# A change to a kernel

A Trainium2 kernel in Tile for eight cores. Each change is traced through the code before it is run; then its result is given, and at the end why.

## The inputs

From the reference program:

~~~python
kernel_name = 'mk_xattn_ffn_d1_seqx_r8_701e8e'
~~~

The reference program's inputs, by name, type and shape, before any split over the cores:

~~~text
x: bfloat16 [4, 256, 256]
ctx_2048: bfloat16 [4, 256, 256]
mask_BxS2_ff1: bfloat16 [4, 256]
L0_xattn_Wq: bfloat16 [256, 256]
L0_xattn_bq: bfloat16 [256]
L0_xattn_Wk: bfloat16 [256, 256]
L0_xattn_bk: bfloat16 [256]
L0_xattn_Wv: bfloat16 [256, 256]
L0_xattn_bv: bfloat16 [256]
L0_xattn_Wqf: bfloat16 [64, 16]
L0_xattn_Wkf: bfloat16 [64, 16]
L0_xattn_Wo: bfloat16 [256, 256]
L0_xattn_bo: bfloat16 [256]
L0_ffn_gate_w: bfloat16 [256, 8]
L0_ffn_w1: bfloat16 [8, 256, 1024]
L0_ffn_b1: bfloat16 [8, 1024]
L0_ffn_w2: bfloat16 [8, 1024, 256]
L0_ffn_b2: bfloat16 [8, 256]
L0_ffn_wd: bfloat16 [8, 256, 32]
L0_ffn_wu: bfloat16 [8, 32, 256]
L0_ffn_sw1: bfloat16 [256, 1024]
L0_ffn_sb1: bfloat16 [1024]
L0_ffn_sw2: bfloat16 [1024, 256]
L0_ffn_sb2: bfloat16 [256]
L0_ffn_swd: bfloat16 [256, 32]
L0_ffn_swu: bfloat16 [32, 256]
~~~

## The kernel

This version passes the check below.

~~~python
import numpy as np
import ml_dtypes
from concourse import mybir
from concourse.masks import make_identity
F32 = mybir.dt.float32
BF = mybir.dt.bfloat16
ALU = mybir.AluOpType
ACT = mybir.ActivationFunctionType
ALL = ("core_a", "core_b", "hbm")
PAIR = ("core_a", "core_b")
GROUPS = [list(range(8))]
CAP = 160
NS = 2 * CAP
NA = 128
NB = NS - NA
def input_shard_spec():
    spec = {
        "x": (PAIR, "hbm", None),
        "ctx_2048": (PAIR, None, None),
        "mask_BxS2_ff1": (PAIR, None),
    }
    for n in ("w1", "w2", "wd", "wu"):
        spec["L0_ffn_" + n] = (ALL, None, None)
    for n in ("b1", "b2"):
        spec["L0_ffn_" + n] = (ALL, None)
    return spec
def _const_b():
    p = np.arange(128)
    center = np.concatenate([np.eye(256) - 1.0 / 256, np.zeros((256, 1)), np.full((256, 1), 1.0 / 256)], axis=1)
    tri = (p[:, None] <= p[None, :]).astype(np.float64)
    slot = np.where(np.arange(NS) < CAP, np.arange(NS) + 1, CAP - 1 - np.arange(NS))
    iota = np.broadcast_to(slot[None, :], (128, NS))
    ipart = np.stack([slot[0:128], slot[128:256], np.tile(slot[256:320], 2)], axis=1)
    eps = np.zeros((128, 8, 17))
    hi = float(np.float32(1e-8).astype(ml_dtypes.bfloat16))
    eps[0, :, 16] = hi
    eps[1, :, 16] = 1e-8 - hi
    vcol = np.zeros((128, 1))
    root = float(np.sqrt(256 * 1e-5))
    vcol[0] = float(np.float32(root).astype(ml_dtypes.bfloat16))
    vcol[1] = root - vcol[0]
    return np.concatenate([center[0:128], center[128:256], tri, iota, eps.reshape(128, 136), ipart, vcol], axis=1).astype(ml_dtypes.bfloat16)
def kernel(tc, ins, outs):
    nc = tc.nc
    W = {k.replace("L0_xattn_", "").replace("L0_ffn_", ""): v for k, v in ins.items()}
    cb_d = nc.inline_tensor(_const_b(), name="cst_b")
    with tc.sbuf_pool(name="sb", bufs=1) as sb, tc.psum_pool(name="psp", bufs=8) as pp:
        def T(shape, dt, name):
            return sb.tile(shape, dt, name=name)
        comm = dict(
            every=T([128, 8, 256], BF, "every"),
            oh=T([128, 8, 2], BF, "oh"),
            sown=T([128, 8, 1], F32, "sown"),
            yA=T([128, 8, 256], BF, "yAall"),
            yB=T([128, 8, 256], BF, "yBall"),
            yC=T([128, 9, 256], BF, "yCall"),
            ofull=T([128, 8, 256], BF, "ofull"),
        )
        ET = mybir.EngineType
        warm = T([128, 512], BF, "warm")
        nc.vector.memset(warm[:], 0.0)
        ident = T([128, 128], BF, "ident")
        eps = T([128, 1], F32, "eps")
        nc.gpsimd.memset(eps[:], 1e-5)
        scr = T([128, 2], F32, "scr")
        nc.scalar.activation(out=scr[:, 0:1], in_=eps[:], func=ACT.Sqrt)
        with (
            tc.collective(replica_groups=GROUPS, shared_outs=[v[:] for v in comm.values()], sems=14) as cc,
            tc.manual_schedule(engines={ET.PE, ET.Activation, ET.DVE, ET.Pool, ET.SP}),
        ):
            _body(tc, nc, ins, outs[0], W, cb_d, sb, pp, T, comm, cc, warm, eps, scr, ident)
def _body(tc, nc, ins, out, W, cb_d, sb, pp, T, comm, cc, warm, eps, scr, ident):
    every, oh, sown = comm["every"], comm["oh"], comm["sown"]
    yAall, yBall, yCall, ofull = comm["yA"], comm["yB"], comm["yC"], comm["ofull"]
    PE, DVE, SC, PL = nc.tensor, nc.vector, nc.scalar, nc.gpsimd
    def ps(name, dt=F32):
        return pp.tile([128, 512 if dt == F32 else 1024], dt, tag="ps", name=name)
    def bcast(sem, dst, src, **kw):
        cc.remote_dma_broadcast_einops(dst[:], src[:], remote_sem=cc.sems[sem], **kw)
        cc.wait_inc(cc.sems[sem], 16, acquire=[dst[:]])
    AG = dict(repeat="R p f -> S p R f")
    A2A = dict(rearrange="R p S f -> S p R f")
    cb = T([128, 516 + 128 + NS + 140], BF, "cb")
    ctx = T([128, 2, 256], BF, "ctx")
    x = T([128, 256], BF, "x")
    wk = T([128, 2, 256], BF, "wk")
    wq = T([128, 2, 256], BF, "wq")
    wv = T([128, 2, 256], BF, "wv")
    wo = T([128, 2, 256], BF, "wo")
    wf = T([64, 2, 16], BF, "wf")
    bk = T([128, 2], BF, "bk")
    bq = T([128, 2], BF, "bq")
    boc = T([128, 2], BF, "boc")
    msk = T([128, 2], BF, "msk")
    gw = T([128, 2, 8], BF, "gw")
    w1 = T([128, 2, 1024], BF, "w1")
    w2 = T([128, 8, 256], BF, "w2")
    b1 = T([128, 8], BF, "b1")
    b1z = T([128, 1024], BF, "b1z")
    sw1 = T([128, 2, 1024], BF, "sw1")
    sw2 = T([128, 8, 256], BF, "sw2")
    sb1 = T([128, 8], BF, "sb1")
    bvz = T([128, 256], BF, "bvz")
    wd = T([128, 2, 128], BF, "wd")
    wu = T([128, 256], BF, "wu")
    swd = T([128, 2, 128], BF, "swd")
    swu = T([128, 256], BF, "swu")
    Z = T([128, 2, 8, 128], BF, "Z")
    def two(a):
        return a.rearrange("(t p) d -> p t d", p=128)
    def half(a, w):
        return a[128 * w:128 * w + 128].rearrange("(t p) -> p t", p=64)
    def col(a):
        return a.rearrange("(t p) -> p t", p=128)
    ones3 = T([128, 192], BF, "ones3")
    ones = ones3[:, 0:128]
    make_identity(nc, ident[:])
    DVE.memset(Z[:], 0.0)
    DVE.memset(bvz[:], 0.0)
    hd = T([128, NS], BF, "hd")
    hsd = T([128, 128], BF, "hsd")
    for t in (b1z, swd, wd, swu, wu):
        DVE.memset(t[:], 0.0)
    DVE.memset(ones3[:], 1.0)
    ebase = T([128, 8], F32, "ebase")
    DVE.memset(ebase[:], float(np.e))
    for o, i in (
        (ctx[:], two(ins["ctx_2048"][0, :, :])),
        (wk[:], two(W["Wk"][:, :])),
        (wf[:, 0, :], W["Wkf"][:, :]),
        (wf[:, 1, :], W["Wqf"][:, :]),
        (x[:], ins["x"][0, :, :]),
        (wv[:], two(W["Wv"][:, :])),
        (wq[:], two(W["Wq"][:, :])),
        (cb[:], cb_d[:, :]),
        (wo[:], two(W["Wo"][:, :])),
        (bvz[0:1, :], W["bv"][:].unsqueeze(0)),
        (sw1[:], two(W["sw1"][:, :])),
    ):
        nc.sync.dma_start(out=o, in_=i)
    for o, i in (
        (bk[:], col(W["bk"][:])),
        (msk[:], col(ins["mask_BxS2_ff1"][0, :])),
        (bq[0:64], half(W["bq"], 0)),
        (bq[64:128], half(W["bq"], 1)),
        (boc[:], col(W["bo"][:])),
        (gw[:], two(W["gate_w"][:, :])),
    ):
        PL.dma_start(out=o, in_=i)
    msk32 = T([128, 2], F32, "msk32")
    PL.tensor_copy(out=msk32[:], in_=msk[:])
    vext = T([128, 2, 16, 17], BF, "vext")
    PL.tensor_copy(out=vext[:, :, :, 16], in_=msk[:].unsqueeze(2).to_broadcast([128, 2, 16]))
    id32 = T([128, 128], F32, "id32")
    sp = T([128, 16, 8], BF, "sp")
    PL.tensor_copy(out=id32[:], in_=ident[:])
    PL.memset(sp[:], 0.0)
    for t in (hd, hsd):
        PL.memset(t[:], 0.0)
        PL.memset(t[32:33, :], 1.0)
    for o, i in (
        (b1z[0:1, :], W["b1"][0, :].unsqueeze(0)),
        (sb1[:], col(W["sb1"][:])),
        (swd[:, :, 0:32], two(W["swd"][:, :])),
        (w1[:], two(W["w1"][0, :, :])),
        (wd[:, :, 0:32], two(W["wd"][0, :, :])),
        (b1[:], col(W["b1"][0, :])),
        (w2[:], two(W["w2"][0, :, :])),
        (wu[0:32, :], W["wu"][0, :, :]),
        (wu[32:33, :], W["b2"][0, :].unsqueeze(0)),
        (sw2[:], two(W["sw2"][:, :])),
        (swu[0:32, :], W["swu"][:, :]),
        (swu[32:33, :], W["sb2"][:].unsqueeze(0)),
    ):
        nc.sync.dma_start(out=o, in_=i)
    def fill(n, cols=512):
        wm = ps("warm_ps")
        for _ in range(n):
            PE.matmul(wm[:, 0:cols], lhsT=warm[:, 0:128], rhs=warm[:, 0:cols], start=True, stop=True)
    fill(4)
    cen = [cb[:, 0:258], cb[:, 258:516]]
    tri = cb[:, 516:644]
    iota = cb[:, 644:644 + NS]
    epsr = cb[:, 644 + NS:780 + NS]
    vcol = cb[:, 783 + NS:784 + NS]
    ipart = cb[:, 780 + NS:783 + NS]
    def zfill(k, cp):
        zf = Z[0:64, k].rearrange("p a b -> p (a b)")
        diag = zf[:, 0:1008].rearrange("p (a b) -> p a b", b=144)[:, :, 0:16]
        cp(out=diag, in_=wf[:, k, :].unsqueeze(1).to_broadcast([64, 7, 16]))
        cp(out=Z[0:64, k, 7, 112:128], in_=wf[:, k, :])
    def bd_mm(k):
        t = ps("bd_ps", BF)
        for h in range(8):
            c = (h % 4) * 128 + (h // 4) * 64 if k else h * 64
            PE.matmul(t[:, c:c + 64], lhsT=Z[:, k, h, :], rhs=ident[:, 0:64], is_transpose=True, start=True, stop=True)
        return t
    def relu(o, i, eng):
        if eng is SC:
            SC.activation(out=o, in_=i, func=ACT.Relu)
        else:
            DVE.tensor_scalar(out=o, in0=i, scalar1=0.0, scalar2=None, op0=ALU.max)
    def bias(o, i, b, eng):
        if eng is SC:
            SC.activation(out=o, in_=i, func=ACT.Identity, bias=b)
        else:
            DVE.tensor_scalar(out=o, in0=i, scalar1=b, scalar2=None, op0=ALU.add)
    def tp(w, name, heads=True):
        t = ps("tp_" + name, BF)
        for a in range(2):
            for b in range(2):
                o = t[:, b * 256:(b + 1) * 256]
                o = o.rearrange("p (t w x) -> p w t x", t=2, w=2)[:, a] if heads else o[:, a * 128:(a + 1) * 128]
                PE.transpose(o, w[:, a, b * 128:(b + 1) * 128], ident[:])
        return t
    def tpe(t, name):
        o = T([128, 2, 256], BF, "T_" + name)
        DVE.tensor_copy(out=o[:], in_=t[:, 0:512].rearrange("p (a b) -> p a b", a=2))
        return o
    zfill(0, SC.copy)
    tp_ctx = tp(ctx, "ctx", False)
    ctxT = tpe(tp_ctx, "ctx")
    tp_wk = tp(wk, "wk", False)
    wkT = T([128, 2, 256], BF, "T_wk")
    for o in range(2):
        DVE.tensor_copy(out=wkT[:, :, o * 128:o * 128 + 128], in_=tp_wk[:, 0:512].rearrange("p (a b) -> p a b", a=2)[:, :, o * 128:o * 128 + 128])
    zfill(1, SC.copy)
    bd0_ps = bd_mm(0)
    bdk = T([128, 512], BF, "bd0")
    SC.copy(out=bdk[:], in_=bd0_ps[:, 0:512])
    mv1 = T([128, 2], F32, "ln1_mv")
    st1 = T([128, 6], F32, "ln1_st")
    DVE.bn_stats(out=st1[:], in_=x[:])
    DVE.bn_aggr(out=mv1[:], in_=st1[:])
    kT = T([128, 2, 256], BF, "kT")
    for o in range(2):
        t = ps("kt")
        for i in range(2):
            PE.matmul(t[:, 0:256], lhsT=wkT[:, i, o * 128:(o + 1) * 128], rhs=ctxT[:, i, :], start=i == 0, stop=i == 1)
        bias(kT[:, o, :], t[:, 0:256], bk[:, o:o + 1], DVE if o else SC)
    sd1 = T([128, 1], F32, "ln1_sd")
    rs1 = T([128, 1], F32, "ln1_rs")
    SC.activation(out=sd1[:], in_=mv1[:, 1:2], func=ACT.Sqrt, bias=eps[:])
    tp_wv = tp(wv, "wv", False)
    DVE.reciprocal(out=rs1[:], in_=sd1[:])
    xn = T([128, 256], BF, "xn")
    DVE.tensor_scalar(out=xn[:], in0=x[:], scalar1=mv1[:, 0:1], scalar2=rs1[:], op0=ALU.subtract, op1=ALU.mult)
    wvT = tpe(tp_wv, "wv")
    kp = T([128, 2, 1024], BF, "kp")
    def keyfeat(n, g, eng):
        t = ps("kp_ps")
        PE.matmul(t[:, 0:512], lhsT=kT[:, g, n * 128:(n + 1) * 128], rhs=bdk[:], start=True, stop=True)
        relu(kp[:, n].rearrange("p (j w f) -> p w j f", w=2, f=64)[:, g], t[:].rearrange("p (j f) -> p j f", f=64), eng)
    keyfeat(0, 0, SC)
    keyfeat(1, 0, DVE)
    keyfeat(0, 1, SC)
    keyfeat(1, 1, SC)
    bd1_ps = bd_mm(1)
    tp_xn = ps("tp_xn", BF)
    for i in range(2):
        PE.transpose(tp_xn[:, i * 128:(i + 1) * 128], xn[:, i * 128:(i + 1) * 128], ident[:])
    tp_wq = tp(wq, "wq")
    xnT = T([128, 2, 128], BF, "T_xn")
    DVE.tensor_copy(out=xnT[:], in_=tp_xn[:, 0:256].rearrange("p (a b) -> p a b", a=2))
    wqT = tpe(tp_wq, "wq")
    for n in range(2):
        t = ps("v_ps")
        o = t[:, 0:256]
        PE.matmul(o, lhsT=ones, rhs=bvz[:], start=True, stop=False)
        for i in range(2):
            PE.matmul(o, lhsT=ctxT[:, i, n * 128:(n + 1) * 128], rhs=wvT[:, i, :], start=False, stop=i == 1)
        vo, vi = vext[:, n, :, 0:16].rearrange("p (j w) c -> p w j c", w=2), o.rearrange("p (w j c) -> p w j c", w=2, c=16)
        if n:
            DVE.tensor_scalar(out=vo, in0=vi, scalar1=msk[:, n:n + 1], scalar2=None, op0=ALU.mult)
        else:
            SC.activation(out=vo, in_=vi, func=ACT.Copy, scale=msk32[:, n:n + 1])
    bdq = T([128, 512], BF, "bd1")
    DVE.tensor_copy(out=bdq[:], in_=bd1_ps[:, 0:512])
    qT = T([128, 2, 128], BF, "qT")
    for o in range(2):
        t = ps("qt")
        for i in range(2):
            PE.matmul(t[:, 0:128], lhsT=wqT[:, i, o * 128:(o + 1) * 128], rhs=xnT[:, i, :], start=i == 0, stop=i == 1)
        bias(qT[:, o, :], t[:, 0:128], bq[:, o:o + 1], SC)
    qp = T([128, 8, 128], BF, "qp")
    def queryfeat(lo, hi, eng):
        t = ps("qp_ps")
        for p in range(lo, hi):
            PE.matmul(t[:, (p - lo) * 128:(p - lo + 1) * 128], lhsT=bdq[:, (p % 4) * 128:(p % 4 + 1) * 128], rhs=qT[:, p // 4, :], start=True, stop=True)
        relu(qp[:, lo:hi, :], t[:, 0:128 * (hi - lo)].rearrange("p (a b) -> p a b", b=128), eng)
    kv = [ps("kv0"), ps("kv1")]
    kvhi = T([128, 2, 136], BF, "kvhi")
    kvlo = T([128, 2, 136], BF, "kvlo")
    for b in range(2):
        for j in range(4):
            p = b * 4 + j
            for n in range(2):
                PE.matmul(kv[b][:, j * 34:(j + 1) * 34], lhsT=kp[:, n, p * 128:(p + 1) * 128], rhs=vext[:, n, 2 * p:2 * p + 2, :].rearrange("p a b -> p (a b)"), start=n == 0, stop=n == 1)
    for b in range(2):
        DVE.tensor_copy(out=kvhi[:, b, :], in_=kv[b][:, 0:136])
    for b in range(2):
        DVE.tensor_tensor(out=kvlo[:, b, :], in0=kv[b][:, 0:136], in1=kvhi[:, b, :], op=ALU.subtract)
    queryfeat(0, 4, SC)
    queryfeat(4, 6, DVE)
    queryfeat(6, 8, SC)
    t = ps("tp_xT", BF)
    for i in range(2):
        PE.transpose(t[:, i * 128:(i + 1) * 128], x[:, i * 128:(i + 1) * 128], ident[:])
    xT = T([128, 2, 128], BF, "T_xT")
    DVE.tensor_copy(out=xT[:], in_=t[:, 0:256].rearrange("p (a b) -> p a b", a=2))
    gwc_ps = ps("gwc_ps")
    for i in range(2):
        for o in range(2):
            PE.matmul(gwc_ps[:, i * 8:(i + 1) * 8], lhsT=cen[o][:, i * 128:(i + 1) * 128], rhs=gw[:, o, :], start=o == 0, stop=o == 1)
    gwhl = T([128, 2, 16], BF, "gwhl")
    gwv = gwc_ps[:, 0:16].rearrange("p (a b) -> p a b", a=2)
    woT = T([128, 2, 258], BF, "woTc")
    for g in range(2):
        t = ps("wo_ps")
        for o in range(2):
            PE.matmul(t[:, 0:258], lhsT=wo[:, o, g * 128:(g + 1) * 128], rhs=cen[o], start=o == 0, stop=o == 1)
        SC.copy(out=woT[:, g, :], in_=t[:, 0:258])
    DVE.tensor_copy(out=gwhl[:, :, 0:8], in_=gwv)
    DVE.tensor_tensor(out=gwhl[:, :, 8:16], in0=gwv, in1=gwhl[:, :, 0:8], op=ALU.subtract)
    nm = [ps("num_ps0"), ps("num_ps1")]
    for t in nm:
        PE.matmul(t[:, 0:136], lhsT=ones, rhs=epsr, start=True, stop=False)
    for kvx in (kvhi, kvlo):
        for b in range(2):
            for j in range(4):
                for hh in range(2):
                    p = b * 4 + j
                    rows = slice(64 * hh, 64 * hh + 64)
                    PE.matmul(nm[hh][:, p * 17:p * 17 + 17], lhsT=qp[rows, p, :], rhs=kvx[rows, b, j * 34 + hh * 17:j * 34 + hh * 17 + 17], start=False, stop=p == 7 and kvx is kvlo)
    g2_ps = ps("g2_ps")
    for i in range(2):
        for k in range(2):
            for o in range(2):
                PE.matmul(g2_ps[:, i * 8:(i + 1) * 8], lhsT=wo[:, o, i * 128:(i + 1) * 128], rhs=gwhl[:, o, k * 8:(k + 1) * 8], start=k + o == 0, stop=k + o == 2)
    g2 = T([128, 16], F32, "g2")
    SC.copy(out=g2[:], in_=g2_ps[:, 0:16])
    lg_ps = ps("lg_ps")
    x1_ps = ps("x1_ps")
    for i in range(2):
        PE.matmul(x1_ps[:, 0:258], lhsT=xT[:, i, :], rhs=cen[i], start=i == 0, stop=False)
        PE.matmul(x1_ps[:, 0:258], lhsT=boc[:, i:i + 1].to_broadcast([128, 128]), rhs=cen[i], start=False, stop=False)
    PE.matmul(x1_ps[:, 256:257], lhsT=ones, rhs=vcol, start=False, stop=False)
    def lg_early():
        for i in range(2):
            for k in range(2):
                PE.matmul(lg_ps[:, 0:8], lhsT=xT[:, i, :], rhs=gwhl[:, i, k * 8:(k + 1) * 8], start=i + k == 0, stop=False)
                PE.matmul(lg_ps[:, 0:8], lhsT=boc[:, i:i + 1].to_broadcast([128, 128]), rhs=gwhl[:, i, k * 8:(k + 1) * 8], start=False, stop=False)
    rden = T([128, 2, 8], F32, "rden")
    attn = T([128, 256], F32, "attn")
    attnv = attn[:].rearrange("p (h j c) -> p h j c", h=2, c=16)
    attnT = T([128, 2, 128], BF, "attnT")
    attnT32 = T([128, 2, 128], F32, "attnT32")
    for hh in range(2):
        nv = nm[hh][:, 0:136].rearrange("p (h c) -> p h c", c=17)
        DVE.reciprocal(out=rden[:, hh, :], in_=nv[:, :, 16])
    for hh in range(2):
        nv = nm[hh][:, 0:136].rearrange("p (h c) -> p h c", c=17)
        DVE.tensor_tensor(out=attnv[:, hh], in0=nv[:, :, 0:16], in1=rden[:, hh, :].unsqueeze(2).to_broadcast([128, 8, 16]), op=ALU.mult)
    at = []
    for g in range(2):
        t = ps("at_ps")
        PE.transpose(t[:, 0:128], attn[:, g * 128:(g + 1) * 128], id32[:])
        at.append(t)
    SC.copy(out=attnT[:, 0, :], in_=at[0][:, 0:128])
    DVE.tensor_copy(out=attnT[:, 1, :], in_=at[1][:, 0:128])
    SC.copy(out=attnT32[:, 0, :], in_=at[0][:, 0:128])
    DVE.tensor_copy(out=attnT32[:, 1, :], in_=at[1][:, 0:128])
    lg_early()
    for g in range(2):
        PE.matmul(x1_ps[:, 0:258], lhsT=attnT[:, g, :], rhs=woT[:, g, :], start=False, stop=g == 1)
    for i in range(2):
        PE.matmul(lg_ps[:, 0:8], lhsT=attnT32[:, i, :], rhs=g2[:, i * 8:(i + 1) * 8], start=False, stop=i == 1)
    sq = T([128, 257], BF, "sq")
    ssq = T([128, 1], F32, "ssq")
    SC.activation(out=sq[:], in_=x1_ps[:, 0:257], func=ACT.Square, accum_out=ssq[:])
    sd2 = T([128, 1], F32, "sd2")
    SC.activation(out=sd2[:], in_=ssq[:], func=ACT.Sqrt, scale=1.0 / 256)
    rs2 = T([128, 1], F32, "rs2")
    mx = T([128, 8], F32, "mx")
    DVE.max(out=mx[:], in_=lg_ps[:, 0:8])
    pay = T([128, 8, 2], BF, "pay")
    xn2 = T([128, 256], BF, "xn2")
    mcol = T([128, 1], F32, "mcol")
    DVE.tensor_copy(out=mcol[:], in_=x1_ps[:, 257:258])
    DVE.reciprocal(out=rs2[:], in_=sd2[:])
    DVE.tensor_tensor(out=pay[:], in0=lg_ps[:, 0:8].unsqueeze(2).to_broadcast([128, 8, 2]), in1=mx[:, 0:2].unsqueeze(1).to_broadcast([128, 8, 2]), op=ALU.is_equal)
    bcast(0, oh, pay, **A2A)
    SC.activation(out=xn2[:], in_=x1_ps[:, 0:256], func=ACT.Copy, scale=rs2[:])
    x1 = T([128, 256], F32, "x1")
    SC.activation(out=x1[:], in_=x1_ps[:, 0:256], func=ACT.Identity, bias=mcol[:])
    for f in range(2):
        cols = slice(f * 128, f * 128 + 128)
        cc.remote_dma_broadcast_einops(every[:, :, cols], xn2[:, cols], remote_sem=cc.sems[1 + 6 * f], **AG)
        cc.wait_inc(cc.sems[1 + 6 * f], 16, acquire=[every[:, :, cols]])
    SC.activation(out=scr[:, 1:2], in_=sd2[:], func=ACT.Gelu)
    dl = T([128, 8], F32, "dl")
    DVE.tensor_scalar(out=dl[:], in0=lg_ps[:, 0:8], scalar1=mx[:, 0:1], scalar2=rs2[:], op0=ALU.subtract, op1=ALU.mult)
    ex = T([128, 8], F32, "ex")
    PL.tensor_tensor(out=ex[:], in0=ebase[:], in1=dl[:], op=ALU.pow)
    GR = [(0, NA, 4), (NA, NB, 2)]
    hps = {}
    def prefill(gi, q):
        o, n, grp = GR[gi]
        t = hps[gi, q] = ps("h_ps")
        for j in range(grp):
            i = q * grp + j
            PE.matmul(t[:, j * n:(j + 1) * n], lhsT=b1z[:, i * 128:(i + 1) * 128], rhs=ones3[:, 0:n], start=j == 0, stop=False)
    prefill(0, 0)
    prefill(0, 1)
    fill(1)
    tp_xn2 = ps("tp_xn2", BF)
    xn2T = T([128, 2, 128], BF, "T_xn2")
    for i in range(2):
        PE.transpose(tp_xn2[:, i * 128:(i + 1) * 128], xn2[:, i * 128:(i + 1) * 128], ident[:])
    DVE.tensor_copy(out=xn2T[:], in_=tp_xn2[:, 0:256].rearrange("p (a b) -> p a b", a=2))
    fill(1, 256)
    hs = T([128, 8, 128], BF, "hs")
    hs_ps = {}
    def up_mm(q, js):
        if q not in hs_ps:
            hs_ps[q] = ps("hs_ps")
        for c in range(2):
            for j in js:
                i = q * 4 + j
                PE.matmul(hs_ps[q][:, j * 128:(j + 1) * 128], lhsT=sw1[:, c, i * 128:(i + 1) * 128], rhs=xn2T[:, c, :], start=c + j == 0, stop=c + j == 4)
    def up_act(q):
        for j in range(4):
            i = q * 4 + j
            SC.activation(out=hs[:, i, :], in_=hs_ps[q][:, j * 128:(j + 1) * 128], func=ACT.Gelu, bias=sb1[:, i:i + 1])
    cum_ps = ps("cum_ps")
    ohf = oh[:].rearrange("p r k -> p (r k)")
    PE.matmul(cum_ps[:, 0:16], lhsT=tri, rhs=ohf, start=True, stop=False)
    for d in range(1, 8):
        PE.matmul(cum_ps[:, 2 * d:16], lhsT=ones, rhs=ohf[:, 0:16 - 2 * d], start=False, stop=d == 7)
    cumv = cum_ps[:, 0:16].rearrange("p (r k) -> p r k", k=2)
    wc = T([128, 8, 2], F32, "wcum")
    DVE.tensor_tensor(out=wc[:], in0=cumv, in1=oh[:], op=ALU.mult)
    s2 = T([128, 8, 1], F32, "s2")
    DVE.tensor_tensor(out=s2[:, :, 0], in0=wc[:, :, 0], in1=wc[:, :, 1], op=ALU.subtract)
    bcast(2, sown, s2, **A2A)
    up_mm(0, range(4))
    up_act(0)
    up_mm(1, range(4))
    up_act(1)
    PM = T([128, 8, NS], BF, "PM")
    xd = T([128, 2, NS], BF, "xd")
    sx = T([128, 1], F32, "sx")
    rsx = T([128, 1], F32, "rsx")
    for r in range(8):
        DVE.tensor_scalar(out=PM[:, r, :], in0=iota, scalar1=s2[:, r, :], scalar2=None, op0=ALU.is_equal)
        if r == 3:
            DVE.reduce_sum(out=sx[:], in_=ex[:], axis=mybir.AxisListType.X)
        if r == 4:
            DVE.reciprocal(out=rsx[:], in_=sx[:])
        if r == 5:
            DVE.tensor_scalar(out=sp[:, 1, :], in0=ex[:], scalar1=rsx[:], scalar2=None, op0=ALU.mult)
    DVE.tensor_copy(out=sp[:, 0, :], in_=sown[:, :, 0])
    xd_ps = [ps("xd_ps0"), ps("xd_ps1")]
    def dispatch(f, rs):
        for r in rs:
            PE.matmul(xd_ps[f][:, 0:NS], lhsT=every[:, r, f * 128:(f + 1) * 128], rhs=PM[:, r, :], start=r == 0, stop=r == 7)
    hsd_ps = ps("hsd_ps")
    for c in range(2):
        PE.matmul(hsd_ps[:, 0:128], lhsT=swd[:, c, :], rhs=xn2T[:, c, :], start=c == 0, stop=c == 1)
    SC.activation(out=hsd[0:32, :], in_=hsd_ps[0:32, 0:128], func=ACT.Gelu)
    dispatch(0, range(4))
    dispatch(1, range(2))
    dispatch(0, range(4, 6))
    dispatch(1, range(2, 3))
    dispatch(0, range(6, 7))
    sp_ps = ps("sp_ps", BF)
    spT = T([16, 128], BF, "spT")
    PE.transpose(sp_ps[:, 0:128], sp[:].rearrange("p k e -> p (k e)"), ident[:])
    dispatch(0, range(7, 8))
    dispatch(1, range(3, 4))
    dispatch(1, range(4, 8))
    spb = T([128, 2, 8, 128], BF, "spb")
    SC.copy(out=xd[:, 0, :], in_=xd_ps[0][:, 0:NS])
    DVE.tensor_copy(out=spT[:], in_=sp_ps[0:16, 0:128])
    sp_d = nc.dram_tensor("sp_scratch", [16, 128], BF)
    nc.sync.dma_start(out=sp_d[:, :], in_=spT[:])
    nc.sync.dma_start(out=spb[:].rearrange("p k e t -> p (k e t)"), in_=sp_d[:, :].rearrange("k t -> (k t)").unsqueeze(0).to_broadcast([128, 2048]))
    DVE.tensor_copy(out=xd[:, 1, :], in_=xd_ps[1][:, 0:NS])
    base = T([128, 256], F32, "base")
    def shared_down():
        sh_ps = ps("sh_ps")
        for i in range(8):
            PE.matmul(sh_ps[:, 0:256], lhsT=hs[:, i, :], rhs=sw2[:, i, :], start=i == 0, stop=False)
        PE.matmul(sh_ps[:, 0:256], lhsT=hsd[:], rhs=swu[:], start=False, stop=True)
        DVE.scalar_tensor_tensor(out=base[:], in0=sh_ps[:, 0:256], scalar=0.2, in1=x1[:], op0=ALU.mult, op1=ALU.add)
    PT = []
    for k in range(3):
        d = T([128, 8 if k < 2 else 4, 128], BF, "PT%d" % k)
        PT.append(d)
    spbv = spb[:].rearrange("p k (e two) t -> p k two e t", two=2)
    def retmat(k):
        if k < 2:
            DVE.scalar_tensor_tensor(out=PT[k][:], in0=spb[:, 0], scalar=ipart[:, k:k + 1], in1=spb[:, 1], op0=ALU.is_equal, op1=ALU.mult)
            return
        for w in range(2):
            h = slice(64 * w, 64 * w + 64)
            DVE.scalar_tensor_tensor(out=PT[k][h], in0=spbv[h, 0, w], scalar=ipart[h, k:k + 1], in1=spbv[h, 1, w], op0=ALU.is_equal, op1=ALU.mult)
    hsb = [T([128, 8, NA], BF, "hA"), T([128, 8, NB], BF, "hB")]
    def up_half(gi, q, c):
        o, n, grp = GR[gi]
        for j in range(grp):
            i = q * grp + j
            PE.matmul(hps[gi, q][:, j * n:(j + 1) * n], lhsT=w1[:, c, i * 128:(i + 1) * 128], rhs=xd[:, c, o:o + n], start=False, stop=j == grp - 1 and c == 1)
        if c:
            SC.activation(out=hsb[gi][:, q * grp:(q + 1) * grp, :], in_=hps[gi, q][:, 0:grp * n].rearrange("p (a b) -> p a b", a=grp), func=ACT.Gelu)
    def up(gi, q):
        o, n, grp = GR[gi]
        t = ps("h_ps")
        for j in range(grp):
            i = q * grp + j
            for c in range(2):
                PE.matmul(t[:, j * n:(j + 1) * n], lhsT=w1[:, c, i * 128:(i + 1) * 128], rhs=xd[:, c, o:o + n], start=c == 0, stop=c == 1)
        for j in range(grp):
            i = q * grp + j
            SC.activation(out=hsb[gi][:, i, :], in_=t[:, j * n:(j + 1) * n], func=ACT.Gelu, bias=b1[:, i:i + 1])
    def down(name):
        gi = int(name != "A")
        if name == "C":
            t = ps("y_ps")
            for i in range(4):
                for w in range(2):
                    PE.matmul(t[64 * w:64 * w + 64, 0:256], lhsT=hsb[1][:, 4 * w + i, 128:192], rhs=w2[:, 4 * w + i, :], start=i == 0, stop=i == 3 and w == 1)
            PE.matmul(t[0:64, 0:256], lhsT=hd[:, 256:320], rhs=wu[:], start=False, stop=True)
            ya = T([128, 256], F32, "yCa")
            y = T([128, 256], BF, "yC")
            SC.copy(out=ya[64:128, :], in_=t[0:64, 0:256])
            DVE.tensor_tensor(out=y[64:128, :], in0=t[64:128, 0:256], in1=ya[64:128, :], op=ALU.add)
            ys[name] = y[64:128, :]
            return
        so = lo = 0
        t = ps("y_ps")
        PE.matmul(t[:, 0:256], lhsT=hd[:, GR[gi][0] + so:GR[gi][0] + so + 128], rhs=wu[:], start=True, stop=False)
        for i in range(8):
            PE.matmul(t[:, 0:256], lhsT=hsb[gi][:, i, so:so + 128], rhs=w2[:, i, :], start=False, stop=i == 7)
        y = T([128, 256], BF, "y" + name)
        if name == "A":
            for f in range(2):
                DVE.tensor_copy(out=y[:, f * 128:f * 128 + 128], in_=t[:, f * 128:f * 128 + 128])
        else:
            SC.copy(out=y[lo:128, :], in_=t[lo:128, 0:256])
        ys[name] = y[lo:128, :]
    ys = {}
    def send():
        for arm in tc.SwitchCoreId([mybir.EngineType.Pool], n=128):
            odd = arm.logical % 2
            for k, (dst, whole, src) in enumerate((
                (yAall[:, :, 0:128], yAall[:, :, 0:128], ys["A"][:, 0:128]),
                (yAall[:, :, 128:256], yAall[:, :, 128:256], ys["A"][:, 128:256]),
                (yBall[:], yBall[:], ys["B"]),
                (yCall[64 * odd:64 * odd + 64, 1 - odd:9 - odd, :], yCall[:], ys["C"]),
            )):
                sem = cc.sems[(3, 12, 4, 5)[k]]
                cc.remote_dma_broadcast_einops(dst, src, remote_sem=sem, **AG)
                cc.wait_inc(sem, 16, acquire=[whole])
    for c in range(2):
        for q in range(2):
            up_half(0, q, c)
    hd_ps = ps("hd_ps")
    for c in range(2):
        PE.matmul(hd_ps[:, 0:NS], lhsT=wd[:, c, :], rhs=xd[:, c, :], start=c == 0, stop=c == 1)
    SC.activation(out=hd[0:32, :], in_=hd_ps[0:32, 0:NS], func=ACT.Gelu)
    for q in range(3):
        up(1, q)
    down("A")
    up(1, 3)
    retmat(0)
    retmat(1)
    down("B")
    down("C")
    retmat(2)
    shared_down()
    send()
    c_ps = [ps("c_ps0"), ps("c_ps1")]
    fin = T([128, 256], BF, "fin")
    srcs = (yAall[:], yBall[:], yCall[:, 1:9:2, :])
    for f, k in ((0, 0), (1, 0), (0, 1), (0, 2), (1, 1), (1, 2)):
        cols = slice(f * 128, f * 128 + 128)
        for e in range(4 if k == 2 else 8):
            PE.matmul(c_ps[f][:, 0:128], lhsT=PT[k][:, e, :], rhs=srcs[k][:, e, cols], start=k + e == 0, stop=k == 2 and e == 3)
        if k == 2:
            DVE.tensor_tensor(out=fin[:, cols], in0=c_ps[f][:, 0:128], in1=base[:, cols], op=ALU.add)
    cc.remote_dma_broadcast_einops(ofull[:, :, 0:128], fin[:, 0:128], remote_sem=cc.sems[13], **AG)
    cc.wait_inc(cc.sems[13], 16, acquire=[ofull[:, :, 0:128]])
    ov = out[:, :, :].flatten().rearrange("(r p f) -> p r f", r=8, p=128)
    lo = 0
    for f, n in enumerate((36, 36, 36, 20)):
        rows = slice(lo, lo + n)
        lo += n
        cc.remote_dma_broadcast_einops(ofull[rows, :, 128:256], fin[rows, 128:256], remote_sem=cc.sems[8 + f], **AG)
        cc.wait_inc(cc.sems[8 + f], 16, acquire=[ofull[rows, :, 128:256]])
        nc.sync.dma_start(out=ov[rows], in_=ofull[rows])
~~~

## The check

Each version is built for the chip and then run in the instruction-level simulator with its race detector on. The run must end, and the outputs must be finite and agree with the reference within bounds. A version can fail by a data race, a semaphore race, a deadlock, NaN or inf, wrong values, a read of memory that it has not written, or a refusal by the build. The simulator fills memory that was never written with NaN and refuses most reads of bytes that still belong to an earlier tile. Tile gives a tile its slot at its first write; tiles of one tag take their slots in the order in which the code first writes them, while other ready work may be reordered; a deadlock over slots is found when the kernel is built. The race detector takes semaphore waits and drains, with what follows from them, as order. Queue order serves between TensorE's matmuls and transposes, except in the row-tile case below; on another engine it does not order a compute instruction's write after an earlier compute instruction's read, whatever the distance. It also counts as data races, when nothing orders them, two engines on one PSUM bank and 32-partition quadrant, reads included; two matmuls from different row tiles of one tiling mode into one bank and quadrant; and two Pool instructions in which different Q7 cores both read or both write the same 16 partitions, the cores being counted from each operand's start partition. A wait on an engine's compute instruction covers its earlier compute instructions. Most reads of SBUF or PSUM bytes last written under another tensor's name are refused, padding included.

## Change 1, to the kernel above

~~~diff
--- before.py
+++ after.py
@@ -2,6 +2,7 @@
 import ml_dtypes
 from concourse import mybir
 from concourse.masks import make_identity
+from concourse.replica_groups import get_cc_xor_peer_info
 F32 = mybir.dt.float32
 BF = mybir.dt.bfloat16
 ALU = mybir.AluOpType
@@ -589,13 +590,17 @@
             PE.matmul(c_ps[f][:, 0:128], lhsT=PT[k][:, e, :], rhs=srcs[k][:, e, cols], start=k + e == 0, stop=k == 2 and e == 3)
         if k == 2:
             DVE.tensor_tensor(out=fin[:, cols], in0=c_ps[f][:, 0:128], in1=base[:, cols], op=ALU.add)
-    cc.remote_dma_broadcast_einops(ofull[:, :, 0:128], fin[:, 0:128], remote_sem=cc.sems[13], **AG)
-    cc.wait_inc(cc.sems[13], 16, acquire=[ofull[:, :, 0:128]])
+    PIECES = [(0, 36), (36, 36), (72, 36), (108, 20)]
+    parts = [(slice(0, 128), slice(0, 128), 13)] + [(slice(lo, lo + n), slice(128, 256), 8 + j) for j, (lo, n) in enumerate(PIECES)]
+    for arm in tc.SwitchCoreId([mybir.EngineType.Pool], n=128):
+        rank = arm.logical % 8
+        node = arm.logical // 128
+        to0 = [get_cc_xor_peer_info((arm.logical % 128) ^ rank ^ r, r, node_id_4=node) for r in range(8)]
+        for rows, cols, sem in parts:
+            me = to0[rank]
+            cc.remote_dma(ofull[rows, rank, cols], fin[rows, cols], remote_sem=cc.sems[sem], pid=me.peer_pid, routing_id=me.peer_routing_id, dma_engine_mask=me.peer_dma_mask)
+            if rank == 0:
+                cc.wait_inc(cc.sems[sem], sum(t.peer_dma_mask.bit_count() for t in to0), acquire=[ofull[rows, :, cols]])
     ov = out[:, :, :].flatten().rearrange("(r p f) -> p r f", r=8, p=128)
-    lo = 0
-    for f, n in enumerate((36, 36, 36, 20)):
-        rows = slice(lo, lo + n)
-        lo += n
-        cc.remote_dma_broadcast_einops(ofull[rows, :, 128:256], fin[rows, 128:256], remote_sem=cc.sems[8 + f], **AG)
-        cc.wait_inc(cc.sems[8 + f], 16, acquire=[ofull[rows, :, 128:256]])
-        nc.sync.dma_start(out=ov[rows], in_=ofull[rows])
+    for lo, n in PIECES:
+        nc.sync.dma_start(out=ov[lo:lo + n], in_=ofull[lo:lo + n])
~~~

### Trace

**Step 1. The hunks.**
- Import hunk: adds `get_cc_xor_peer_info`, a build-time helper. It touches no memory.
- Final hunk, removed: the broadcasts of `fin` into `ofull` on sems 13 and 8..11, each with `wait_inc(..., 16)` on every core.
- Final hunk, added: a Pool `SwitchCoreId` with 128 arms. In each arm five `cc.remote_dma` copies go from `fin[rows, cols]` to `ofull[rows, rank, cols]`. Waits on sems 13, 8, 9, 10, 11 stand under `if rank == 0`.
- Store hunk: four `nc.sync.dma_start` copies from `ofull[lo:lo + n]` to `ov`, now after the switch and outside any arm.
- No pool tag, PSUM bank or tile shape changes.

**Step 2. Piece indices.** `PIECES` gives rows 0..36, 36..72, 72..108 and 108..128, and 36+36+36+20 = 128. `parts` has the half 0..128 × 0..128 on sem 13, then the four pieces × 128..256 on sems 8, 9, 10, 11. These are the sems and rows of the removed loop. `sems=14` allows indices 0..13. Sems 3, 12, 4, 5 belong to `send()`, sems 0 and 2 to the `bcast` calls, and 1 and 7 to the `every` halves. There is no overlap.

**Step 3. Shapes.** For the first part `fin[0:128, 0:128]` is [128,128], and `ofull[0:128, rank, 0:128]` is [128,128] once the integer index drops its dimension. For the last part both sides are [20,128]. Both tiles are BF, so there is no cast. Both tiles are SBUF, so DMA may reach them. The shapes hold.

**Step 4. Peer arithmetic.** For arm 5, rank = 5 and `(5 % 128) ^ 5 ^ r` = r, so `to0[r]` describes core r with xor distance r, whose peer is core 0. `me = to0[5]` aims core 5 at core 0. For arm 13, rank = 5, `13 ^ 5 ^ r` = 8 ^ r, so the target is core 8, the first core of that group. For arm 0, `to0[0]` is xor 0, a copy to itself. `node` is 0 in every arm. Every sender of a group therefore targets only its rank 0.

**Step 5. Counts at rank 0.** Question: can rank 0's wait be met too early or never? Each sem receives one DMA from each of 8 ranks. The wait asks for the sum of the eight `peer_dma_mask.bit_count()` values. If each DMA engine in the mask posts one increment, the total matches exactly. The DMA page of the Trainium skill has each participating engine's last descriptor post a +1 that lands after its data. Whether `cc.remote_dma` uses the full mask for a 36-row piece is not in the printed lines. The expression is at least consistent with the helper's own mask, and all eight contributions are required, so no subset meets the wait. No fault is shown here.

**Step 6. Source readiness.** Does Pool send `fin` before it is written? `fin[:, 0:128]` is written by DVE `tensor_tensor` at (0, 2), and `fin[:, 128:256]` at (1, 2), both before the switch in program order. The arms read the same tile under its own name, so Tile's dependency tracking covers the read. Within an arm the first part waits only for columns 0..128 by need; at worst the switch waits for both. That costs time only.

**Step 7. Rank 0's stores.** On rank 0, `wait_inc` acquires `ofull[rows, :, cols]` for each of five parts, which together cover all 128 rows × 8 × 256. The four stores read `ofull[0:36]`, `[36:72]`, `[72:108]`, `[108:128]`. Slots 0..7 of dimension 1 are written by ranks 0..7. Rank 0's output is complete.

**Step 8. The other ranks' stores.** Question: who writes `ofull` on cores 1 to 7? The stores

`nc.sync.dma_start(out=ov[lo:lo + n], in_=ofull[lo:lo + n])`

stand outside the switch and carry no rank condition, so core 1 issues all four.
- Core 1's arm runs `cc.remote_dma(ofull[rows, rank, cols], fin[rows, cols], ..., pid=me.peer_pid, ...)`. With `me = to0[1]` the bytes land in core 0's `ofull[:, 1, :]`.
- No core has core 1 as its target, by step 4: all five parts use `to0[rank]`.
- A search for another writer finds `ofull=T([128, 8, 256], BF, "ofull")`, the entry in `shared_outs`, and the line that binds the local name. There is no memset, copy or DMA into it. The removed broadcasts with `AG` were its only writers.

Middle trip, core 4: the same, destination core 0's slot 4. Last trip, core 7: the same, slot 7. So on seven cores of eight all 128 × 2048 elements of `ofull` are unwritten when SP copies them to `out`.

**Step 9. Does anything hold that copy back or make it harmless?** Non-zero ranks have no wait on sems 8..11 or 13, so nothing blocks; there is no hang either, since nothing waits for increments that never come. `sb` has `bufs=1` and `ofull` has its own name, so the printed lines give the bytes no earlier tile to belong to. Memory never written is filled with NaN, so core 1's `ov[0:36]` is NaN in every column, and so on to row 128.

**Step 10. Are those outputs examined?** The passing kernel delivers the full result on all eight cores, and `out` has the full shape `r=8, p=128` on each. The printed lines contain no rule that only rank 0's copy counts. If only rank 0 were compared and the DMA read were not inspected, the version would come out right. That is the open point.

**Step 11. Neighbours.** On Pool the switch follows `send()` and its waits. Rank 0's arm holds five more instructions than the others, and how the join accounts for that is the builder's matter; the Trainium skill does not say. No new Pool compute shares partitions, and no PSUM is touched.

**Step 12. Weighing.** Indices, shapes, peers and counts close. What remains is certain on every schedule: ranks 1..7 store an `ofull` that nobody fills. It should surface as NaN in their outputs, or, named by cause, as a read of unwritten memory. Since unwritten memory is filled with NaN rather than refused, NaN is the likelier form. The remaining chance of passing rests on only rank 0 being checked.

Verdict before the run: it produces NaN or inf (chance of passing: 36 in 100).

### Result

The version read memory that it had not written, or went out of bounds.

~~~text
concourse.bass_interp.WorkerFailure: Worker process crashed during simulation: 2 (exit code 1), 3 (exit code 1), 4 (exit code 1), 5 (exit code 1), 6 (exit code 1), 7 (exit code 1)
Worker 2 raised RuntimeError: Attempt to read data for sbuf tensor ofull_106 (id: 12) accessed memory that's uninitialized
(The other workers' errors are in this exception's `raised`, and on stderr.)
~~~

## Why change 1 failed

Another version passed the same check. Against the failing version:

~~~diff
--- before.py
+++ after.py
@@ -159,6 +159,7 @@
     for t in (hd, hsd):
         PL.memset(t[:], 0.0)
         PL.memset(t[32:33, :], 1.0)
+    PL.memset(ofull[:], 0.0)
     for o, i in (
         (b1z[0:1, :], W["b1"][0, :].unsqueeze(0)),
         (sb1[:], col(W["sb1"][:])),
~~~

The message lists workers 2 to 7 as crashed and prints worker 2's error, which names `ofull`. In the changed code every arm sends with `me = to0[rank]`, so all five parts from all eight ranks land in rank 0's `ofull[rows, rank, cols]`. The removed broadcasts were the only writers of `ofull` on the other ranks. The four `nc.sync.dma_start(out=ov[lo:lo + n], in_=ofull[lo:lo + n])` stand after the switch without a rank condition. A store after the join waits for the largest announced count, but the join pads the other arms up to it, so these cores do not hang: they read bytes nobody wrote. The headline omits worker 8; by the code it has the same fault, and the printed part does not say why it is missing.

The deciding rule, from the check's text and the message, is that a read of unwritten memory fails. In the passing kernel the broadcasts filled `ofull` on every core.

`PL.memset(ofull[:], 0.0)` gives those bytes a writer. It silences the check and does not deliver the result: ranks 1 to 7 then store zeros. Since that version passes, their outputs are likely not compared. On a chip (not run), without the memset, those ranks would store stale bytes while rank 0's output is complete, so only the checker objects, as long as rank 0's copy alone counts.

The trace in hindsight. Step 8 decided it: no core but rank 0 receives `ofull`. The cause is right, the predicted form is not. Step 12's "filled with NaN rather than refused" is false: the read was refused as uninitialized; with it falls step 9's "is NaN in every column". Step 12's "rests on only rank 0 being checked" is false too: the read is refused whether or not the other ranks' outputs are compared. Step 9's "Non-zero ranks have no wait" is false: stores after the join wait for the largest count, which padding supplies. Step 11's "five more instructions" is false: by default `wait_inc` executes nothing, so it adds none. Step 5 rested on a guess about the engine mask; the passing version, with the same count, met it. Step 10's doubt is settled in part: zeros on the other ranks pass. The trace named no second fault.

To carry over. When an all-gather is narrowed to one rank, check every unconditional read of the destination on the other ranks: it needs a writer there, even if that rank's output is not compared.
